# A change to a kernel

A Trainium2 kernel in raw Bass. Each change is traced through the code before it is run; then its result is given, and at the end why.

## The inputs

From the reference program:

~~~python
kernel_name = 'mk_recurrent_d1_jaxref_r4_60df3b'
~~~

The reference program's inputs, by name, type and shape:

~~~text
L0_attn_x: float32 [8, 512, 256]
L0_attn_w_q: float32 [256, 256]
L0_attn_w_k: float32 [256, 256]
L0_attn_w_v: float32 [256, 256]
L0_ffn_wqkv: float32 [2, 256, 1536]
L0_ffn_q_scale: float32 [2, 64]
L0_ffn_k_scale: float32 [2, 64]
L0_ffn_wo: float32 [2, 512, 256]
L0_ffn_ln_g: float32 [2, 256]
L0_ffn_ln_b: float32 [2, 256]
L0_ffn_w1: float32 [2, 256, 1364]
L0_ffn_b1: float32 [2, 1364]
L0_ffn_w2: float32 [2, 682, 256]
L0_ffn_b2: float32 [2, 256]
~~~

## The kernel

This version passes the check below. Parts that the changes do not touch are left out, as marked.

~~~python
from contextlib import ExitStack
import numpy as np
import concourse.bass as bass
from concourse import mybir
ALU = mybir.AluOpType
ACT = mybir.ActivationFunctionType
AX = mybir.AxisListType
F32 = mybir.dt.float32
F32R = mybir.dt.float32r
BF16 = mybir.dt.bfloat16
P = 128
B, N, D = 8, 512, 256
TT = N // P
KD = D // P
HEADS, DH = 8, 64
INNER = HEADS * DH
HID = int(D * 4 * 2 / 3)
HFULL = HID // P
HREM = HID - HFULL * P
HT = HFULL + 1
W1T = 2 * HFULL + 1
GATE0 = 64
LAYERS = 2
# ... lines 24 to 30 left out
SILU = "silu_and_others"
# ... lines 32 to 40 left out
def along(ap, n):
    return ap.unsqueeze(2).broadcast_to([ap.shape[0], ap.shape[1], n])
def up32(n):
    return (n + 31) // 32 * 32
class Weights:
    def __init__(self, ctx, nc, io):
        def sb(name, shape, dt=F32):
            return ctx.enter_context(nc.sbuf_tensor("w_" + name, shape, dt))
        self.io = io
# ... lines 50 to 57 left out
        self.w2_hi = sb("w2_hi", [P, HT, D], F32R)
        place = up32(nc.sbuf_base)
        self.w2_lo = sb("w2_lo", [P, HT, D], F32R)
        self.w2_raw = nc.alloc_sbuf_tensor_at("w_w2_raw", [P, HT, D], F32, offset=place)
        self.gcol = sb("g", [P, LAYERS, KD])
        self.bcol = sb("b", [P, LAYERS, KD])
        self.b1raw = sb("b1raw", [P, LAYERS, W1T])
        self.b1col = sb("b1", [P, LAYERS, W1T])
        self.b2col = sb("b2", [P, LAYERS, KD])
        self.cosT = sb("cos", [P, LAYERS, TT, 2, DH])
        self.sinT = sb("sin", [P, LAYERS, TT, 2, DH])
        self.maskT = sb("mask", [P, 2 * P], BF16)
        names = ("wq_in0 wq_in1 w1_in small tabs w1pad w2pad wo_in wo_hi wo_lo w2_in w2_hi w2_lo b1pad wq_hi wq_lo w1_hi w1_lo b1_ps b1_sb").split()
        self.S = {n: ctx.enter_context(nc.semaphore("w_" + n)) for n in names}
    def load_wqkv(self, sp, layer, stage):
        for k in range(KD):
            sp.dma_start(stage[:, k, :], self.io["wqkv"][layer, k * P:(k + 1) * P]).then_inc(self.S[f"wq_in{k}"], 16)
    def load_w1(self, sp, layer, stage):
        w1 = self.io["w1"][layer].rearrange("(k p) n -> p k n", p=P)
# ... lines 77 to 81 left out
    def load_wo(self, sp, layer):
        sp.dma_start(self.wo_raw[:, :, :], self.io["wo"][layer].rearrange("(k p) n -> p k n", p=P)).then_inc(self.S["wo_in"], 16)
    def load_w2(self, sp, layer):
        sp.dma_start(self.w2_raw[:, 0:HFULL, :], self.io["w2"][layer, 0:HFULL * P].rearrange("(k p) n -> p k n", p=P)).then_inc(self.S["w2_in"], 16)
        sp.dma_start(self.w2_raw[0:HREM, HFULL, :], self.io["w2"][layer, HFULL * P:HID]).then_inc(self.S["w2_in"], 16)
    def load_small(self, sp, scl, scls):
        io, small = self.io, self.S["small"]
        sp.dma_start(self.maskT[:, :], io["fmask"]).then_inc(small, 16)
        sp.wait_ge(self.S["b1pad"], 1)
        for l in range(LAYERS):
            sp.dma_start(self.cosT[:, l], io["fcos"]).then_inc(small, 16)
            sp.dma_start(self.sinT[:, l], io["fsin"]).then_inc(small, 16)
            for j, n in enumerate(("q_scale", "k_scale")):
                row = io[n][l:l + 1, :]
                sp.dma_start(scl[:, l, j, :], row.broadcast_to([P, DH])).then_inc(small, 16)
                for s in range(2):
                    sp.dma_start(scls[:, l, j, s * DH // 2:(s + 1) * DH // 2],
                                 row[:, (1 - s) * DH // 2:(2 - s) * DH // 2].broadcast_to([P, DH // 2])).then_inc(small, 16)
            for dst, n in ((self.gcol, "ln_g"), (self.bcol, "ln_b"), (self.b2col, "b2")):
                sp.dma_start(dst[:, l, :], io[n][l].rearrange("(k p) -> p k", p=P), allow_slow_non_contiguous=True).then_inc(small, 16)
            b1 = io["b1"][l]
            for s in range(2):
                full = b1[s * HID:s * HID + HFULL * P].rearrange("(j p) -> p j", p=P)
                sp.dma_start(self.b1raw[:, l, s * HFULL:(s + 1) * HFULL], full, allow_slow_non_contiguous=True).then_inc(small, 16)
                rest = b1[s * HID + HFULL * P:(s + 1) * HID].rearrange("(p j) -> p j", j=1)
                sp.dma_start(self.b1raw[s * GATE0:s * GATE0 + HREM, l, 2 * HFULL:W1T], rest, allow_slow_non_contiguous=True).then_inc(small, 16)
    SMALL = 16 * (1 + LAYERS * (2 + 2 * 3 + 3 + 4))
# ... lines 109 to 111 left out
    def high_w1(self, act, layer, stage, k):
        act.wait_ge(self.S["w1_in"], 64 * (layer + 1))
        act.wait_ge(self.S["small"], self.SMALL)
# ... lines 115 to 118 left out
    def low_w1(self, dve, layer, stage, k):
        dve.wait_ge(self.S["w1_hi"], KD * layer + k + 1)
        dve.scalar_tensor_tensor(out=self.w1_lo[:, k, :], in0=stage[:, k, :], scalar=self.gcol[:, layer, k:k + 1],
                                 in1=self.w1_hi[:, k, :].bitcast(F32), op0=ALU.mult, op1=ALU.subtract).then_inc(self.S["w1_lo"], 1)
# ... lines 123 to 128 left out
    def w2_parts(self, layer):
        return ((slice(0, P), slice(0, HT)),) if layer == 0 else ((slice(0, P), slice(0, HFULL)), (slice(0, HREM), slice(HFULL, HT)))
# ... lines 131 to 140 left out
    def b1_products(self, pe, layer, stage, ps):
        pe.wait_ge(self.S["w1_in"], 64 * (layer + 1))
        pe.wait_ge(self.S["small"], self.SMALL)
# ... lines 144 to 150 left out
def attention_block(nc, outer, io, W, xT, ident, identb, ones, epsc):
    ctx = ExitStack()
    with ctx:
# ... lines 154 to 160 left out
        stage_q = sb("aw_stage", [P, KD, 3 * INNER])
        wraw = stage_q[:, 0, :].rearrange("p (k n) -> p k n", k=3 * KD)
# ... lines 163 to 165 left out
        cosT, sinT, x_in = (tables[:, j * TT * D:(j + 1) * TT * D].rearrange("p (t d) -> p t d", t=TT) for j in range(3))
        stage1 = tables[:, 0:KD * W1T * P].rearrange("p (k n) -> p k n", k=KD)
        scl = sb("a_scl", [P, LAYERS, 2, DH])
        scls = sb("a_scls", [P, LAYERS, 2, DH])
        maskT = sb("a_mask", [P, N], BF16)
        stats = sb("a_stats", [P, TT, 6])
        mv = sb("a_mv", [P, TT, 2])
        spare = sb("a_spare", [P, 1])
        lnv = sb("a_lnv", [P, TT])
        rstd = sb("a_rstd", [P, TT])
        xn = sb("a_xn", [P, TT, D])
        hhi = sb("a_hhi", [P, KD, N], F32R)
        hlo = sb("a_hlo", [P, KD, N], F32R)
        raw = sb("a_raw", [P, 2, QKW])
        t2 = sb("a_t2", [P, 2, QKW])
        rot = sb("a_rot", [P, TT, QKW])
        V = sb("a_v", [P, TT, D])
        QK = sb("a_qk", [P, 2 * KD, N])
        Pr = sb("a_p", [P, TT, N])
        PT = sb("a_pt", [P, TT, N])
        nb = sb("a_nb", [P, TT])
        sums = sb("a_sums", [P, TT])
        rinv = sb("a_rinv", [P, TT])
        O = sb("a_o", [P, TT, D])
        ring = [pb("a_ring0"), pb("a_ring1")]
        psT = pb("a_psT")
        psS = [pb("a_psS0"), pb("a_psS1")]
        psP = [pb("a_psP0"), pb("a_psP1")]
        psO = pb("a_psO")
        w_bank = (ring[0], ring[1], psT)
        qkT_bank = (psT, psP[0])
        names = ("id_in id_bf consts w_in c_in w_tr w_hi w_lo x_in0 bn agg lnv rstd xn xT_ps xT_hi xT_sb xT_lo "
                 "proj_ps proj_sb t2_done t1_done rot_done qkT_ps qkT_sb s_ps m_bias exp_done "
                 "rinv_done pT_ps pT_sb o_ps o_sb out_dma").split()
        S = {n: sem(n) for n in names}
        block = ctx.enter_context(nc.Block())
        x_v = io["x"].rearrange("b (t p) d -> b p t d", p=P)
        s_v = io["s"].rearrange("b (t p) d -> b p t d", p=P)
        w_scale = (1.0 / 16, 1.0, 1.0)
        assert D == 256
        TILES = 2 * TT
        def pipeline(e, step):
            step(0, True, False)
            with e.Fori(1, B - 1) as i:
                step(i, True, True)
            step(B - 1, True, True)
            step(B, False, True)
        def has_next(i, front):
            return front and not (isinstance(i, int) and i == B - 1)
        WS = W.S
        @block.sync
        def _(sp):
            sp.dma_start(x_in[:, :, :], x_v[0]).then_inc(S["x_in0"], 16)
            for j, w in enumerate(("wq", "wk", "wv")):
                if j == 0:
                    sp.dma_start(ident[:, :], io["ident"]).then_inc(S["id_in"], 16)
                sp.dma_start(wraw[:, KD * j:KD * (j + 1), :], io[w].rearrange("(k p) d -> p k d", p=P)).then_inc(S["w_in"], 16)
# ... lines 223 to 238 stand in the diff
                if isinstance(i, int) and i == B - 1:
                    W.load_w1(sp, 0, stage1)
            pipeline(sp, step)
            sp.wait_ge(S["out_dma"], 16 * (B + 1))
# ... lines 243 to 253 stand in the diff
                        ge(pool, S["proj_sb"], TILES * i + t + 1)
                        ge(pool, S["rot_done"], TT * i + t - 1)
                        src = raw[:, t % 2, :].rearrange("p (q c s) -> p q c s", q=2, s=2)
                        dst = t2[:, t % 2, :].rearrange("p (q c s) -> p q c s", q=2, s=2)
# ... lines 258 to 263 stand in the diff
            act.preload_act_table_set(NLE)
            def proj(i, t):
                n = TILES * i + t
                ge(act, S["proj_ps"], n + 1)
                if t < TT:
                    ge(act, S["rot_done"], TT * i + t - 1)
                    act.activation(raw[:, t % 2, :], ring[t % 2][:, :], ACT.Copy).then_inc(S["proj_sb"], 1)
                else:
                    act.activation(V[:, t - TT, :], ring[t % 2][:, 0:D], ACT.Copy).then_inc(S["proj_sb"], 1)
            def norm(i):
                ge(act, S["agg"], i + 1)
                act.activation(lnv[:, :], mv[:, :, 1], ACT.Ln, bias=epsc[:, 0:1]).then_inc(S["lnv"], 1)
                ge(act, S["lnv"], i + 1)
                act.activation(rstd[:, :], lnv[:, :], ACT.Exp, scale=-0.5).then_inc(S["rstd"], 1)
            def high(i):
                ge(act, S["xT_ps"], i + 1)
                for k in (1, 0):
                    act.activation(hhi[:, k, :], ring[k][:, :], ACT.Copy).then_inc(S["xT_hi"], 1)
            def copy_x(i):
                ge(act, S["xT_lo"], KD * i + 1)
                act.activation(xT[:, bass.ds(i, 1), X1:X1 + N], ring[1][:, :].unsqueeze(1), ACT.Copy).then_inc(S["xT_sb"], 1)
            def softmax(i, t):
                w = (t + 1) * P
# ... lines 287 to 298 left out
            def step(i, front, back):
                if front:
                    high(i)
                if back:
# ... lines 303 to 305 left out
                if back:
                    softmax(i, 1)
                if not front:
                    W.high_wqkv(act, 0, stage_q, 0)
                if back:
# ... lines 311 to 313 left out
                if back:
# ... lines 315 to 317 left out
                if not front:
                    W.high_wqkv(act, 0, stage_q, 1)
                if back:
# ... lines 321 to 323 left out
                if back:
# ... lines 325 to 327 left out
                if back:
# ... lines 329 to 331 left out
                if back:
# ... lines 333 to 336 left out
                    W.high_wo(act, 0)
                    W.high_w2(act, 0)
                if front:
                    qk_evac(i, 0)
                    qk_evac(i, 1)
                    proj(i, TT)
                    qk_evac(i, 2)
                    proj(i, TT + 1)
                    qk_evac(i, 3)
                    proj(i, TT + 2)
                    proj(i, TT + 3)
            act.wait_ge(S["consts"], 1)
            norm(0)
            for j in range(3):
                act.wait_ge(S["w_tr"], j + 1)
                act.activation(whi[:, :, j * D:(j + 1) * D], w_bank[j][:, :].rearrange("p (k o) -> p k o", k=KD), ACT.Copy,
                               scale=w_scale[j]).then_inc(S["w_hi"], 1)
            pipeline(act, step)
        @block.vector
        def _(dve):
            dve.memset(epsc[:, :], EPS).then_inc(S["consts"], 1)
            dve.memset(ones[:, :], 1.0 / D)
            dve.memset(xT[:, :, X1 - 1], 0.0)
# ... lines 360 to 366 stand in the diff
                    dve.bn_stats(stats[:, t, :], x_in[:, t, :]).then_inc(S["bn"], 1)
            def moments(i):
                ge(dve, S["bn"], TT * (i + 1))
                dve.memset(spare[:, :], 0.0)
                for t in range(TT):
                    last = dve.bn_aggr(mv[:, t, :], stats[:, t, :])
                last.then_inc(S["agg"], 1)
            def normal(i):
                ge(dve, S["rstd"], i + 1)
                for t in range(TT):
                    last = dve.tensor_scalar(xn[:, t, :], x_in[:, t, :], mv[:, t, 0:1], rstd[:, t:t + 1], ALU.subtract, ALU.mult)
                last.then_inc(S["xn"], 1)
            def low(i):
                ge(dve, S["xT_ps"], i + 1)
                for k in (1, 0):
                    ge(dve, S["xT_hi"], KD * i + KD - k)
                    dve.tensor_tensor(hlo[:, k, :], ring[k][:, :], hhi[:, k, :].bitcast(F32), ALU.subtract).then_inc(S["xT_lo"], 1)
                dve.tensor_copy(xT[:, bass.ds(i, 1), 0:N], ring[0][:, :].unsqueeze(1)).then_inc(S["xT_sb"], 1)
            def rotate(i, t):
                ge(dve, S["proj_sb"], TILES * i + t + 1)
                r = rot[:, t, :].rearrange("p (q d) -> p q d", q=2)
                tab = cosT[:, t, :].unsqueeze(1).broadcast_to([P, 2, D])
                dve.tensor_tensor(r, raw[:, t % 2, :].rearrange("p (q d) -> p q d", q=2), tab, ALU.mult).then_inc(S["t1_done"], 1)
# ... lines 390 to 403 left out
            def step(i, front, back):
                if back:
# ... lines 406 to 408 left out
                else:
                    dve.wait_ge(S["rot_done"], TT * B)
                    dve.wait_ge(S["xn"], B)
                    dve.wait_ge(S["t2_done"], 2 * TT * B)
                    dve.memset(stage1[:, :, 2 * HFULL * P:], 0.0).then_inc(WS["w1pad"], 1)
                if back:
# ... lines 415 to 425 left out
                if back:
# ... lines 427 to 430 left out
                if back:
                    p_copy(i, 2)
                if front:
                    rotate(i, 1)
                if back:
                    inverse(i, 3)
                    p_copy(i, 3)
                if not front:
                    for k in range(KD):
                        W.low_wqkv(dve, 0, stage_q, k)
                    for k in range(KD):
                        W.low_w1(dve, 0, stage1, k)
                    W.low_wo(dve, 0)
                    W.low_w2(dve, 0)
                    W.b1_columns(dve, 0, psT)
                if front:
                    rotate(i, 2)
                    rotate(i, 3)
            statistics(0)
            moments(0)
            normal(0)
            dve.wait_ge(S["id_in"], 16)
            dve.tensor_copy(identb[:, :], ident[:, :]).then_inc(S["id_bf"], 1)
            for j in range(3):
                dve.wait_ge(S["w_hi"], j + 1)
# ... lines 456 to 467 stand in the diff
                                            wraw[:, KD * j + o, k * P:(k + 1) * P], ident[:, :])
                last.then_inc(S["w_tr"], 1)
            pe.wait_ge(S["id_bf"], 1)
            pe.wait_ge(S["w_lo"], 3)
            def x_transposes(i):
                ge(pe, S["xn"], i + 1)
                for k in range(KD):
                    ge(pe, S["proj_sb"], TILES * i + k - 1 if not isinstance(i, int) or i else 0)
                    for t in range(TT):
                        last = pe.transpose(ring[k][:, t * P:(t + 1) * P], xn[:, t, k * P:(k + 1) * P], ident[:, :])
                last.then_inc(S["xT_ps"], 1)
            def project(i, t):
                c0, w = (0, QKW) if t < TT else (QKW, D)
                tok = slice((t % TT) * P, (t % TT + 1) * P)
                if t < 2:
                    ge(pe, S["xT_lo"], KD * (i + 1))
                    ge(pe, S["xT_sb"], KD * (i + 1))
                else:
                    ge(pe, S["proj_sb"], TILES * i + t - 1)
                m = 0
                for k in range(KD):
                    for a, w_ in ((hhi, whi), (hhi, wlo), (hlo, whi)):
                        last = pe.matmul(ring[t % 2][:, 0:w], a[:, k, tok], w_[:, k, c0:c0 + w], start=(m == 0), stop=(m == 3 * KD - 1))
# ... lines 491 to 522 left out
            def step(i, front, back):
                if front:
                    x_transposes(i)
                if back:
# ... lines 527 to 532 left out
                if back:
# ... lines 534 to 538 left out
                if back:
# ... lines 540 to 543 left out
                if back:
# ... lines 545 to 548 left out
                if back:
# ... lines 550 to 562 left out
def layers_block(nc, outer, io, W, xT, ident, identb, ones, epsc):
    ctx, stack = ExitStack(), ExitStack()
    with ctx, stack:
# ... lines 566 to 574 left out
        cosT, sinT, maskT = W.cosT, W.sinT, W.maskT
        att_place = up32(nc.sbuf_base)
        att = sb("att", [P, 2, B * TT * D])
# ... lines 578 to 600 left out
        U_hi, U_lo = sb("u_hi", [P, HT, N], F32R), sb("u_lo", [P, HT, N], F32R)
# ... lines 602 to 625 left out
        S = {n: sem(n) for n in names}
        WS = W.S
        xs = att[:, :, :].rearrange("p j (b t d) -> p j b t d", b=B, t=TT)
        xs_in = [sem(f"xs_in{b}") for b in range(B)]
        y_of = (psP[:, N:2 * N], psS[:, N:2 * N])
        block = stack.enter_context(nc.Block())
        def columns_of(u):
            return slice(384, 896) if u % 2 else slice(0, 384)
        def heads_of(ap, n):
            return ap.rearrange("p (h d) -> p h d", h=n)
        def pipeline(e, step):
            step(0, 0, None)
            with e.Fori(1, B - 1) as i:
                step(i, 0, 0)
            step(B - 1, 0, 0, True)
            step(B, 1, 0)
            with e.Fori(B + 1, 2 * B) as i:
                step(i, 1, 1)
            step(2 * B, None, 1)
        @block.sync
        def _(sp):
            sp.wait_ge(S["s_ps"], UNITS * B)
            W.load_wqkv(sp, 1, stage)
            sp.wait_ge(S["wo_ps"], B)
            W.load_wo(sp, 1)
            W.load_w1(sp, 1, stage1)
            sp.wait_ge(S["w2_ps"], KD * B)
            W.load_w2(sp, 1)
            sp.wait_ge(S["wo_ps"], LAYERS * B)
            for b in range(B):
                for j, n in enumerate(("x", "s")):
                    sp.dma_start(xs[:, j, b], io[n][b].rearrange("(t p) d -> p t d", p=P)).then_inc(xs_in[b], 16)
            for b in range(B):
                out = io["out"][b].rearrange("(t p) d -> p t d", p=P)
                ge(sp, S["sum_done"], b + 1)
                if b < B - 1:
                    sp.dma_start(out, xs[:, 0, b]).then_inc(S["out_done"], 16)
                else:
                    sp.dma_start(out[:, :, 0:P], xs[:, 0, b, :, 0:P]).then_inc(S["out_done"], 16)
                    ge(sp, S["sum_done"], B + 1)
                    sp.dma_start(out[:, :, P:], xs[:, 0, b, :, P:]).then_inc(S["out_done"], 16)
            sp.wait_ge(S["out_done"], 16 * (B + 1))
        @block.gpsimd
        def _(pool):
# ... lines 670 to 673 left out
            def scale(i, t):
# ... lines 675 to 678 left out
                pool.tensor_tensor(r, r, along(rn[:, t, :], DH), ALU.mult).then_inc(S["rot_done"], 1)
# ... lines 680 to 682 left out
            def u_low(i, j, attn):
                rows = P if j < HFULL else HREM
                ge(pool, S["u_hi"], HT * (i - 1) + j + 1)
                pool.tensor_tensor(U_lo[0:rows, j, :], gate_of(j, attn)[0:rows, :], U_hi[0:rows, j, :].bitcast(F32), ALU.subtract).then_inc(S["u_lo"], 1)
            def step(i, la, lf, last=False):
# ... lines 688 to 697 left out
                if attn:
# ... lines 699 to 703 left out
                    low((i + 1) % B, i + 2)
                if attn and ffn:
                    for j in range(HT):
                        u_low(i, j, attn)
                if attn:
                    for u in range(UNITS):
                        ge(pool, S["rinv_done"], UNITS * i + u + 1)
                        inv = rinv[:, u % 3, :]
                        if u % 2:
                            pr = Pr[u % 3].rearrange("p (g c) -> p g c", g=4)
                            pool.tensor_tensor(pr, pr, along(inv, 2 * P), ALU.mult).then_inc(S["p_done"], 1)
                        else:
                            pr = Pr[u % 3].rearrange("p (h c) -> p h c", h=2)
                            inv = inv.rearrange("p (h t) -> p h t", h=2)
                            pool.tensor_tensor(pr[:, :, P:2 * P], pr[:, :, P:2 * P], inv[:, :, 0:1].broadcast_to([P, 2, P]), ALU.mult)
                            pool.tensor_tensor(pr[:, :, 2 * P:], pr[:, :, 2 * P:], inv[:, :, 1:2].broadcast_to([P, 2, 2 * P]), ALU.mult).then_inc(S["p_done"], 1)
# ... lines 720 to 722 left out
        def _(act):
            act.preload_act_table_set(NLE)
# ... lines 725 to 748 left out
            def gelu(i, j, l, attn):
                u = i - 1
                ge(act, S["w1_ps"], HT * u + j + 1)
                if j >= 4:
                    ge(act, S["u_lo"], HT * u + j - 3)
# ... lines 754 to 759 left out
            def u_high(i, j, attn):
                rows = P if j < HFULL else HREM
                ge(act, S["u_done"], HT * (i - 1) + j + 1)
                act.activation(U_hi[0:rows, j, :], gate_of(j, attn)[0:rows, :], ACT.Copy).then_inc(S["u_hi"], 1)
# ... lines 764 to 767 left out
            def silu(n):
                b, c = n // KD, n % KD
                ge(act, S["y_ps"], n + 1)
                act.activation(xT[:, b, c * X1:c * X1 + N], y_of[n % 2], ACT.Silu).then_inc(S["silu_done"], 1)
# ... lines 772 to 774 left out
            def softmax(i, u, ffn):
                ge(act, S["pT_ps"], UNITS * i + u - 2)
                if ffn and u < 2:
                    ge(act, S["u_lo"], HT * (i - 1) + 2 * u + 4)
# ... lines 779 to 782 left out
                        ge(act, S["m_bias"], 2 * (UNITS * i + u) + g // 2 + 1)
                    last = act.activation(Pr[u % 3][:, g * 2 * P + c0:(g + 1) * 2 * P], ps[:, g * 2 * P + c0:(g + 1) * 2 * P], ACT.Exp,
                                          bias=nb[:, u % 3, g:g + 1], scale=-1.0, accum_out=sums[:, u % 3, g:g + 1])
                last.then_inc(S["exp_done"], 1)
            def step(i, la, lf, last=False):
                attn, ffn = la is not None, lf is not None
                turn = attn and ffn and la != lf
                def square():
                    ge(act, S["d_done"], i)
                    act.activation(sqF[:, :, :], dF, ACT.Square).then_inc(S["sqF_done"], 1)
                def inverse_deviation():
                    ge(act, S["var_ps"], i)
                    act.activation(rstdF[:, :], psF[:, N:2 * N], ACT.Ln, bias=epsc[:, 0:1]).then_inc(S["lnF_done"], 1)
                    ge(act, S["lnF_done"], i)
                    act.activation(psF[:, 0:N], rstdF[:, :], ACT.Exp, scale=-0.5).then_inc(S["rstdF_done"], 1)
                def high_f():
                    ge(act, S["hn_done"], i)
                    act.activation(fhi[:, :, :], dF, ACT.Copy).then_inc(S["f_hi"], 1)
                if not attn:
                    act.preload_act_table_set(SILU)
                    for n in range(9):
                        silu(n)
                    square()
# ... lines 806 to 819 stand in the diff
                    evacuate(i, 0)
                    if ffn:
                        square()
                    evacuate(i, 1)
                if attn and ffn:
                    inverse_deviation()
                if attn:
                    evacuate(i, 2)
                if ffn:
                    high_f()
                if attn:
                    evacuate(i, 3)
                    inverse_norm(i, 3)
                for j in range(HT):
                    if ffn:
                        gelu(i, j, lf, attn)
                    if ffn and j:
                        u_high(i, j - 1, attn)
                    if attn and j < TT:
                        q_evac(i, j)
                    if attn and j == 1:
                        high((i + 1) % B, i + 2)
                    if turn and j == TT:
                        W.high_wo(act, 1)
                if attn:
                    act.preload_act_table_set(NLE)
                    if ffn:
                        u_high(i, HT - 1, attn)
# ... lines 848 to 864 left out
        def _(dve):
# ... lines 866 to 870 left out
            def rotate(i, t, l, between=None):
                n = TT * i + t
                for j in range(2):
# ... lines 874 to 876 left out
                    bank, own = proj_of[(3 * t + j) % 4], slice(j * INNER, (j + 1) * INNER)
                    dve.tensor_tensor(heads_of(rot[:, t, own], HEADS), heads_of(bank, HEADS),
                                      cosT[:, l, t, j, :].unsqueeze(1).broadcast_to([P, HEADS, DH]), ALU.mult)
                    src = bank.rearrange("p (h s d) -> p h s d", h=HEADS, s=2)
                    dst = t2[t % 2][:, own].rearrange("p (h s d) -> p h s d", h=HEADS, s=2)
                    tab = sinT[:, l, t, j, :].rearrange("p (s d) -> p s d", s=2)
                    for s in range(2):
                        last = dve.tensor_tensor(dst[:, :, s, :], src[:, :, 1 - s, :], tab[:, s, :].unsqueeze(1).broadcast_to([P, HEADS, DH // 2]), ALU.mult)
# ... lines 885 to 887 left out
                dve.tensor_reduce(ssq[:, t, 0, :], sq[t % 2].rearrange("p (h d) -> p h d", d=DH), AX.X, ALU.add).then_inc(S["ssq_done"], 1)
                ge(dve, S["ssq_done"], n + 1)
                dve.tensor_reduce(lnq[:, t, :], ssq[:, t].rearrange("p a c -> p c a"), AX.X, ALU.max).then_inc(S["clamped"], 1)
            def gated(i, j, l, attn):
                ge(dve, S["gelu_done"], HT * (i - 1) + j + 1)
                gate, value = hidden_of[j % 2]
                u = gate_of(j, attn)
                if j < HFULL:
                    dve.scalar_tensor_tensor(out=u, in0=value, scalar=b1col[:, l, j:j + 1], in1=u,
                                             op0=ALU.add, op1=ALU.mult).then_inc(S["u_done"], 1)
                else:
                    dve.scalar_tensor_tensor(out=u[0:HREM, :], in0=gate[0:HREM, :], scalar=b1col[0:HREM, l, 2 * HFULL:W1T],
                                             in1=u[0:HREM, :], op0=ALU.add, op1=ALU.mult).then_inc(S["u_done"], 1)
            def u_low(i, j, attn):
                rows = P if j < HFULL else HREM
                ge(dve, S["u_hi"], HT * (i - 1) + j + 1)
                dve.tensor_tensor(U_lo[0:rows, j, :], gate_of(j, attn)[0:rows, :], U_hi[0:rows, j, :].bitcast(F32), ALU.subtract).then_inc(S["u_lo"], 1)
            def add_ffn(i, c, l):
                ge(dve, S["w2_ps"], KD * (i - 1) + c + 1)
                xk = xT[:, bass.ds(i - 1 - B * l, 1), c * X1:c * X1 + N]
                dve.scalar_tensor_tensor(out=xk, in0=down_of[c].unsqueeze(1), scalar=b2col[:, l, c:c + 1], in1=xk,
                                         op0=ALU.add, op1=ALU.add).then_inc(S["x_ffn"], 1)
            def combine(b, few=slice(0, KD)):
                n = b + few.start + 1
                ge(dve, S["silu_done"], KD * b + few.stop)
                ge(dve, xs_in[b], 32)
                g = xT[:, b, 0:2 * X1].rearrange("p (k c) -> p k c", k=KD)[:, few, 0:N].rearrange("p k (t d) -> p k t d", t=TT)
                x, s = (xs[:, j, b].rearrange("p t (k d) -> p k t d", k=KD)[:, few] for j in range(2))
                dve.tensor_tensor(g, g, s, ALU.mult).then_inc(S["prod_done"], 1)
                ge(dve, S["prod_done"], n)
                dve.tensor_tensor(x, g, x, ALU.add).then_inc(S["sum_done"], 1)
# ... lines 919 to 937 left out
                ge(dve, S["o_hi"], PAIRS * i + pair + 1)
                dve.tensor_tensor(OT_lo[:, pair, :], ring[pair % 2][:, :], OT_hi[:, pair, :].bitcast(F32), ALU.subtract).then_inc(S["o_lo"], 1)
            def k_evac(i, t):
                ge(dve, S["kT_ps"], TT * i + t + 1)
                dve.tensor_copy(KT[:, :, t * P:(t + 1) * P], psS[:, 512:1024].rearrange("p (a c) -> p a c", c=P)).then_inc(S["kT_sb"], 1)
            def step(i, la, lf, last=False):
                attn, ffn = la is not None, lf is not None
                turn = attn and ffn and la != lf
                def less_mean():
                    ge(dve, S["h_ready"], i)
                    ge(dve, S["mean_ps"], i)
                    for k in range(KD):
                        last = dve.tensor_tensor(dF[:, k], dF[:, k], psF[:, 0:N], ALU.subtract)
                    last.then_inc(S["d_done"], 1)
                def sum_squares():
                    ge(dve, S["sqF_done"], i)
                    dve.tensor_tensor(sqF[:, 0, :], sqF[:, 0, :], sqF[:, 1, :], ALU.add).then_inc(S["sq_sum"], 1)
                def normalize():
                    ge(dve, S["rstdF_done"], i)
                    ge(dve, S["d_done"], i)
                    for k in range(KD):
                        last = dve.tensor_tensor(dF[:, k], dF[:, k], psF[:, 0:N], ALU.mult)
                    last.then_inc(S["hn_done"], 1)
# ... lines 961 to 968 stand in the diff
                    combine(2)
                    combine(3)
                    gated(i, 0, lf, attn)
                    combine(4)
                    for j in range(1, HT):
                        gated(i, j, lf, attn)
                        u_low(i, j - 1, attn)
# ... lines 976 to 983 stand in the diff
                if attn:
                    rotate(i, 0, la, less_mean if ffn else None)
                if attn and ffn:
                    sum_squares()
                if attn:
                    rotate(i, 1, la)
                if attn and ffn:
                    normalize()
                if attn:
                    rotate(i, 2, la)
                    rotate(i, 3, la)
                for j in range(HT):
                    if ffn:
                        gated(i, j, lf, attn)
                    if attn and j < TT:
                        k_evac(i, j)
                if turn:
                    ge(dve, S["u_done"], HT * i)
                    dve.memset(stage1[:, :, 2 * HFULL * P:], 0.0).then_inc(WS["w1pad"], 1)
                    W.low_wo(dve, 1)
                if attn:
                    for u in range(UNITS + 3):
                        if u < UNITS:
# ... lines 1007 to 1028 left out
                if attn:
                    ge(dve, S["wo_ps"], i + 1)
                    for k in range(KD):
                        xk = xT[:, bass.ds(i - B * la, 1), k * X1:k * X1 + N]
                        dve.tensor_tensor(xk, xk, psF[:, k * N:(k + 1) * N].unsqueeze(1), ALU.add).then_inc(S["x_attn"], 1)
# ... lines 1034 to 1036 left out
                    h = h_view(xT, i - B * la)
                    dve.tensor_tensor(rstdF[:, :].unsqueeze(1), h[:, 0:1, :], h[:, 1:2, :], ALU.add).then_inc(S["h_sum"], 1)
                    dve.tensor_scalar(dF, h, 1.0, None, ALU.mult).then_inc(S["h_ready"], 1)
            pipeline(dve, step)
        @block.tensor
        def _(pe):
# ... lines 1043 to 1063 left out
            def hidden(i, j, attn):
# ... lines 1065 to 1069 left out
                if j >= 2:
                    ge(pe, S["u_done"], HT * u + j - 1)
# ... lines 1072 to 1079 left out
            def down(i, c, tiles):
                for k in tiles:
                    if c == 0:
                        ge(pe, S["u_lo"], HT * (i - 1) + k + 1)
                    for m, (w, u) in enumerate(((W.w2_hi, U_hi), (W.w2_hi, U_lo), (W.w2_lo, U_hi))):
                        last = pe.matmul(down_of[c], w[:, k, c * P:(c + 1) * P], u[:, k, :], start=(k == 0 and m == 0), stop=(k == HT - 1 and m == 2))
                if HT - 1 in tiles:
                    last.then_inc(S["w2_ps"], 1)
# ... lines 1088 to 1097 left out
            def scores(i, u):
# ... lines 1099 to 1105 left out
                for tt in range(2):
                    t = half * 2 + tt
                    c0 = 0 if t else P
                    for par in range(2):
                        rows = slice(par * DH, (par + 1) * DH)
                        last = pe.matmul(ps[:, par * 512 + tt * 2 * P + c0:par * 512 + (tt + 1) * 2 * P], QT[rows, pair, t * P:(t + 1) * P],
                                         KT[rows, pair, max(t - 1, 0) * P:(t + 1) * P], start=True, stop=True, skip_group_check=True)
# ... lines 1113 to 1125 left out
            def values(i, pair, ffn):
# ... lines 1127 to 1134 left out
                for t in range(TT):
                    w = 2 * P if t < TT - 1 else P
                    for par in range(2):
                        rows, h = slice(par * DH, (par + 1) * DH), 2 * pair + par
                        last = pe.matmul(ring[pair % 2][rows, t * P:t * P + w], V[:, t, h * DH:(h + 1) * DH], PT[:, par, t * 2 * P:t * 2 * P + w],
                                         start=(t == 0), stop=(t == TT - 1), skip_group_check=True)
                last.then_inc(S["o_ps"], 1)
            def turned_back(n):
                b, c = n // KD, n % KD
                ge(pe, S["x_ffn"], KD * (B + b) + (c + 1 if b == B - 1 else KD))
                ge(pe, S["silu_done"], n - 1)
                for t in range(TT):
                    last = pe.transpose(y_of[n % 2][:, t * P:(t + 1) * P], xT[:, b, c * X1 + t * P:c * X1 + (t + 1) * P], ident[:, :])
                last.then_inc(S["y_ps"], 1)
            def output(i, pairs):
                for a in pairs:
                    ge(pe, S["o_lo"], PAIRS * i + a + 1)
                    for c in range(KD):
                        for m, (w, o) in enumerate(((W.wo_hi, OT_hi), (W.wo_hi, OT_lo), (W.wo_lo, OT_hi))):
                            last = pe.matmul(psF[:, c * N:(c + 1) * N], w[:, a, c * P:(c + 1) * P], o[:, a, :],
                                             start=(a == 0 and m == 0), stop=(a == PAIRS - 1 and m == 2))
                if PAIRS - 1 in pairs:
                    last.then_inc(S["wo_ps"], 1)
            def step(i, la, lf, last=False):
                attn, ffn = la is not None, lf is not None
                turn = attn and ffn and la != lf
                if not attn:
# ... lines 1162 to 1180 stand in the diff
                    pe.wait_ge(WS["wq_lo"], KD * LAYERS)
                if attn:
                    project(i, 0)
                if attn and ffn:
                    mean(i)
                if attn:
                    project(i, 1)
                if attn and ffn:
                    variance(i)
                if attn:
                    project(i, 2)
                    project(i, 3)
                for j in range(HT):
                    if ffn:
                        hidden(i, j, attn)
                    if attn and j < TT:
                        transposes(i, j)
                if attn:
                    scores(i, 0)
                    if ffn:
                        ge(pe, S["u_done"], HT * (i - 1) + HFULL)
                    scores(i, 1)
                if ffn:
                    ge(pe, S["x_attn"], KD * i)
                    down(i, 0, range(0, 4))
                if attn:
                    for u in range(2, UNITS + 3):
                        if u < UNITS:
                            scores(i, u)
                        if ffn and u in (2, 4):
                            down(i, 0, range(3 + u // 2, 4 + u // 2))
# ... lines 1212 to 1215 left out
                        if ffn and u == UNITS - 1:
                            ge(pe, S["exp_done"], UNITS * i + UNITS - 1)
                            down(i, 1, range(0, 3))
                        if ffn and u == UNITS:
                            down(i, 1, range(3, 5))
                        if ffn and u == UNITS + 1:
                            down(i, 1, range(5, HT))
                        if turn and u == UNITS + 1:
                            W.b1_products(pe, 1, stage1, psS[:, N:2 * N])
                    if turn:
                        pe.wait_ge(WS["wo_lo"], LAYERS)
# ... lines 1227 to 1229 left out
                    if turn:
                        pe.wait_ge(WS["w1_lo"], KD * LAYERS)
                        pe.wait_ge(WS["w2_lo"], LAYERS)
            pe.wait_ge(WS["wq_lo"], KD)
            pe.wait_ge(WS["w1_lo"], KD)
            pe.wait_ge(WS["wo_lo"], 1)
            pe.wait_ge(WS["w2_lo"], 1)
            pipeline(pe, step)
        stack.close()
def build(nc, io):
    with ExitStack() as ctx:
        xT = ctx.enter_context(nc.sbuf_tensor("xT", [P, B, XW], F32))
# ... lines 1242 to 1245 left out
        W = Weights(ctx, nc, io)
        attention_block(nc, ctx, io, W, xT, ident, identb, ones, epsc)
        layers_block(nc, ctx, io, W, xT, ident, identb, ones, epsc)
def shape_constants():
# ... lines 1250 to 1257 left out
    half = np.arange(0, DH, 2, dtype=f)
    inv = (f(1.0) / np.power(f(10000.0), half / f(DH))).astype(f)
    fr = pos[:, None] * inv[None, :]
    fr = np.concatenate([fr, fr], axis=-1)
    base = (half + f(0.4 * DH)) / f(1.4 * DH)
# ... lines 1263 to 1266 left out
    sign = np.concatenate([-np.ones(DH // 2, f), np.ones(DH // 2, f)])
    fcos = np.stack([f(-QK_SCALE) * (c * xs), c / xs], axis=1)
    fsin = np.stack([f(-QK_SCALE) * (s * xs * sign), s / xs * sign], axis=1)
    def rows(a):
# ... lines 1271 to 1277 left out
    return dict(acos=rows(acos), asin=rows(asin), fcos=rows(fcos), fsin=rows(fsin), amask=amask, fmask=fmask, ident=np.eye(P, dtype=f))
# ... lines 1279 to 1281 left out
def kernel(**inputs):
# ... lines 1283 to 1287 left out
    arrays, io = {}, {}
# ... lines 1289 to 1292 left out
    for key, a in arrays.items():
        io[key[3:]] = nc.dram_tensor(key, a.shape, mybir.dt.from_np(a.dtype), kind="ExternalInput").ap()
    io["s"] = nc.dram_tensor("scratch_s", (B, N, D), F32, kind="Internal").ap()
    io["out"] = nc.dram_tensor("out_dram", (B, N, D), F32, kind="ExternalOutput").ap()
    build(nc, io)
    r = _run(nc, [arrays], core_ids=[0])
    return r.results[0]["out_dram"]
~~~

## The check

Each version is built for the chip and then run in the instruction-level simulator with its race detector on. The run must end, and the outputs must be finite and agree with the reference within bounds. A version can fail by a data race, a semaphore race, a deadlock, NaN or inf, wrong values, a read of memory that it has not written, or a refusal by the build. The simulator fills memory that was never written with NaN and refuses most reads of bytes that still belong to an earlier tile. The race detector takes semaphore waits and drains, with what follows from them, as order. Queue order serves between TensorE's matmuls and transposes, except in the row-tile case below; on another engine it does not order a compute instruction's write after an earlier compute instruction's read, whatever the distance. It also counts as data races, when nothing orders them, two engines on one PSUM bank and 32-partition quadrant, reads included; two matmuls from different row tiles of one tiling mode into one bank and quadrant; and two Pool instructions in which different Q7 cores both read or both write the same 16 partitions, the cores being counted from each operand's start partition. A wait on an engine's compute instruction covers its earlier compute instructions. Most reads of SBUF or PSUM bytes last written under another tensor's name are refused, padding included.

## Change 1, to the kernel above

~~~diff
--- before.py
+++ after.py
@@ -223,16 +223,19 @@
             sp.dma_start(cosT[:, :, :], io["acos"]).then_inc(S["c_in"], 16)
             sp.dma_start(sinT[:, :, :], io["asin"]).then_inc(S["c_in"], 16)
             sp.dma_start(maskT[:, :], io["amask"]).then_inc(S["c_in"], 16)
-            W.load_small(sp, scl, scls)
-            W.load_wo(sp, 0)
-            sp.wait_ge(WS["w2pad"], 1)
-            W.load_w2(sp, 0)
-            sp.wait_ge(S["w_tr"], 3)
-            W.load_wqkv(sp, 0, stage_q)
+            def layer_weights():
+                W.load_small(sp, scl, scls)
+                W.load_wo(sp, 0)
+                sp.wait_ge(WS["w2pad"], 1)
+                W.load_w2(sp, 0)
+                sp.wait_ge(S["w_tr"], 3)
+                W.load_wqkv(sp, 0, stage_q)
             def step(i, front, back):
                 if has_next(i, front):
                     ge(sp, S["xn"], i + 1)
                     sp.dma_start(at(x_in[:, :, :].unsqueeze(1), 0), x_v[bass.ds(i + 1, 1)].rearrange("b p t d -> p b t d")).then_inc(S["x_in0"], 16)
+                if not back:
+                    layer_weights()
                 if back:
                     ge(sp, S["o_sb"], TT * i)
                     sp.dma_start(s_v[bass.ds(i - 1, 1)].rearrange("b p t d -> p b t d"), O[:, :, :].unsqueeze(1)).then_inc(S["out_dma"], 16)
@@ -243,11 +246,12 @@
         @block.gpsimd
         def _(pool):
             pool.wait_ge(S["c_in"], 48)
-            pool.wait_ge(WS["small"], W.SMALL)
-            for l in range(LAYERS):
-                for tab, s in ((W.cosT, scl), (W.sinT, scls)):
-                    rows = tab[:, l].rearrange("p t j d -> p t (j d)")
-                    pool.tensor_tensor(rows, rows, s[:, l].rearrange("p j d -> p (j d)").unsqueeze(1).broadcast_to([P, TT, 2 * DH]), ALU.mult).then_inc(WS["tabs"], 1)
+            def layer_tables():
+                pool.wait_ge(WS["small"], W.SMALL)
+                for l in range(LAYERS):
+                    for tab, s in ((W.cosT, scl), (W.sinT, scls)):
+                        rows = tab[:, l].rearrange("p t j d -> p t (j d)")
+                        pool.tensor_tensor(rows, rows, s[:, l].rearrange("p j d -> p (j d)").unsqueeze(1).broadcast_to([P, TT, 2 * DH]), ALU.mult).then_inc(WS["tabs"], 1)
             def step(i, front, back):
                 if front:
                     for t in range(TT):
@@ -258,6 +262,8 @@
                         tab = sinT[:, t, :].rearrange("p (c s) -> p c s", s=2).unsqueeze(1).broadcast_to([P, 2, D // 2, 2])
                         pool.tensor_tensor(dst[:, :, :, 0], src[:, :, :, 1], tab[:, :, :, 0], ALU.mult).then_inc(S["t2_done"], 1)
                         pool.tensor_tensor(dst[:, :, :, 1], src[:, :, :, 0], tab[:, :, :, 1], ALU.mult).then_inc(S["t2_done"], 1)
+                else:
+                    layer_tables()
             pipeline(pool, step)
         @block.scalar
         def _(act):
@@ -360,7 +366,6 @@
             dve.memset(W.b1raw[:, :, :], 0.0).then_inc(WS["b1pad"], 1)
             dve.memset(W.w2_raw[:, HFULL, :], 0.0).then_inc(WS["w2pad"], 1)
             dve.memset(spare[:, :], 0.0).then_inc(S["out_dma"], 16)
-            dve.wait_ge(S["c_in"], 48)
             def statistics(i):
                 ge(dve, S["x_in0"], 16 * (i + 1))
                 for t in range(TT):
@@ -456,12 +461,13 @@
                 part = slice(j * D, (j + 1) * D)
                 dve.scalar_tensor_tensor(out=wlo[:, :, part], in0=w_bank[j][:, :].rearrange("p (k o) -> p k o", k=KD), scalar=w_scale[j],
                                          in1=whi[:, :, part].bitcast(F32), op0=ALU.mult, op1=ALU.subtract).then_inc(S["w_lo"], 1)
+            dve.wait_ge(S["c_in"], 48)
             pipeline(dve, step)
         @block.tensor
         def _(pe):
             pe.wait_ge(S["id_in"], 16)
-            pe.wait_ge(S["w_in"], 48)
             for j in range(3):
+                pe.wait_ge(S["w_in"], 16 * (j + 1))
                 for k in range(KD):
                     for o in range(KD):
                         last = pe.transpose(w_bank[j][:, k * D + o * P:k * D + (o + 1) * P],
@@ -806,14 +812,17 @@
                     silu(9)
                     act.preload_act_table_set(NLE)
                     inverse_deviation()
+                    act.preload_act_table_set(SILU)
                     high_f()
+                    for n in range(10, 14):
+                        silu(n)
                     for j in range(HT):
                         gelu(i, j, lf, attn)
                         if j:
                             u_high(i, j - 1, attn)
                     u_high(i, HT - 1, attn)
                     act.preload_act_table_set(SILU)
-                    for n in range(10, 2 * B):
+                    for n in range(14, 2 * B):
                         silu(n)
                     return
                 if attn:
@@ -961,8 +970,8 @@
                 if not attn:
                     less_mean()
                     combine(0)
+                    sum_squares()
                     combine(1)
-                    sum_squares()
                     normalize()
                     ge(dve, S["f_hi"], i)
                     dve.tensor_tensor(flo[:, :, :], dF, fhi[:, :, :].bitcast(F32), ALU.subtract).then_inc(S["f_lo"], 1)
@@ -976,8 +985,8 @@
                     u_low(i, HT - 1, attn)
                     combine(5)
                     add_ffn(i, 0, lf)
+                    combine(7, slice(0, 1))
                     combine(6)
-                    combine(7, slice(0, 1))
                     add_ffn(i, 1, lf)
                     combine(7, slice(1, 2))
                     return
@@ -1162,19 +1171,18 @@
                     for n in range(4):
                         turned_back(n)
                     mean(i)
-                    for n in range(4, 9):
+                    for n in range(4, 10):
                         turned_back(n)
                     variance(i)
-                    turned_back(9)
+                    for n in range(10, 14):
+                        turned_back(n)
                     for j in range(HT):
                         hidden(i, j, attn)
                     ge(pe, S["x_attn"], KD * i)
                     down(i, 0, range(HT))
-                    for n in range(10, 14):
-                        turned_back(n)
-                    down(i, 1, range(0, 2))
+                    down(i, 1, range(0, 3))
                     turned_back(14)
-                    down(i, 1, range(2, HT))
+                    down(i, 1, range(3, HT))
                     turned_back(15)
                     return
                 if turn:
~~~

### Trace

1. Hunks in order.
- Sync: the `layer_weights()` loads move into `step` under `if not back` (small, wo_in, w2_in, wq_in, stage_q, w2_raw).
- Pool: the table products (`tabs`) move to `else: layer_tables()`.
- DVE: `dve.wait_ge(S["c_in"], 48)` moves from before `statistics` to just before `pipeline(dve, step)`.
- PE: `pe.wait_ge(S["w_in"], 48)` becomes `pe.wait_ge(S["w_in"], 16 * (j + 1))` inside the j loop.
- Scalar tail: the SILU preload and `silu(10..13)` now come before the gelu loop.
- DVE tail: `sum_squares` comes before `combine(1)`, and `combine(7, slice(0, 1))` comes before `combine(6)`.
- PE tail: `turned_back` 9 and 10..13 come earlier, and `down(i, 1, ...)` is split at 3.

2. Sync deferral: how often does it run? `pipeline` calls step(0, True, False), the Fori with back True, step(7, True, True) and step(8, False, True). `not back` holds only at trip 0, so it runs once. There, `ge(sp, S["xn"], 1)` comes first. `xn` comes from `normal(0)`, which needs x_in0, bn, agg and rstd, and none of these needs a layer weight. `b1pad` and `w2pad` are early DVE memsets. `w_tr` 3 still stands before the stage_q overwrite of wraw. At step 0 no later load is owed to an engine that blocks these. No cycle appears.

3. Pool deferral: `front` is False only at step(8), so `layer_tables` also runs once. It waits for `SMALL`, which was issued at sync step 0. DVE's `stage1` memset waits for `t2_done` 2*TT*B = 64, and Pool supplies that before step 8. scl and scls stay live until the attention block closes. The printed lines do not show the `tabs` waiters. Nothing printed asks for `tabs` before that point.

4. Does moving DVE's `c_in` wait expose the mask or the tables? cosT is read by `rotate`, inside the pipeline and after the new wait. Pool has its own `c_in` 48 wait. PE formerly inherited the order through `id_bf`, which is now signalled before the wait. PE score work first needs rotated q and k, and those follow `rotate` on DVE, after `c_in`. A mask read in the scores would therefore still be ordered. The score lines themselves are left out, but the `qkT` chain implied by the names gives the order.

5. PE weight waits. Who increments `w_in`? The sync loop issues three DMAs, for wq, wk and wv, each with `.then_inc(S["w_in"], 16)`. Between them only the ident DMA is issued, and there is no wait. All three can therefore be in flight on one semaphore. At j = 0, PE waits for >= 16 and transposes `wraw[:, 0..1, ...]`. At j = 1 it waits for 32, and at j = 2 for 48.

6. Can 16 be reached without wq being complete? The Trainium skill's DMA page says a transfer is spread over up to 16 engines, each posting its own +1, and completion is not FIFO per issuing engine. When two in-flight DMAs share a semaphore, a wait for 16·(k+1) can pass early, because the later DMA's increments fill the count. Here ten increments from wq and six from wk satisfy `>= 16` while part of `wraw[:, 0:2]` is still unwritten. The same holds at 32 with wv. Only 48, the full total, is unambiguous. `id_in` is a separate semaphore and says nothing about w_in. Nothing else on PE orders it: before the loop there is only `pe.wait_ge(S["id_in"], 16)`. So two waits can be met by different increments, on every schedule, and at the very start of the program.

7. For contrast, other shared DMA semaphores: `x_in0` issues each next load only after `xn` i+1, so one is in flight at a time. `small` and `c_in` are waited at totals, 16·31 and 48. The wq loads use one semaphore per k, and `xs_in` uses one per b, waited at 32. The w_in waits are partial.

8. Scalar and PE tail at i = 16. `turned_back(13)` waits for `silu_done` 12 and x_ffn KD*(8+6)+2 = 30; fifteen earlier ffn steps gave 30. `silu(10)` follows `high_f`, which needs `hn_done`, which needs `rstdF_done` and so var_ps. PE issues variance before `turned_back(10)`. `square` follows silu(8), which needs y_ps 9, given by `turned_back(8)` before variance. No cycle arises. Do the hidden products write `psP[:, N:2*N]` while silu(12) reads it? The `hidden_of` assignment is left out, so this stays unsettled.

9. DVE tail, first swap: `sum_squares` waits for sqF_done 16, which follows silu(8). By then `combine(1)`'s silu_done 4 is already met. The swap is harmless.

10. DVE tail, second swap: `combine` computes `n = b + few.start + 1`, increments `prod_done` once and waits for `prod_done >= n`. Combines 0 to 5 leave prod_done at 6. `combine(7, slice(0, 1))` now comes seventh. n = 7 + 0 + 1 = 8, its product raises prod_done to 7, and DVE then waits for 8. The next increment belongs to `combine(6)`, later on the same DVE stream. In the old order combine(6) gave 7 with n = 7, and the half combine gave 8 with n = 8. The new order blocks DVE for ever. x_ffn 32, sum_done 7 and the output DMAs never come.

11. `down(i, 1, range(0, 3))` before `turned_back(14)`: x_ffn 31 comes from `add_ffn(i, 0)`, which precedes the stuck combine. The split itself closes.

12. Weighing: two faults stand. The hang of step 10 is certain but lies at the last trip of the second block. The partial `w_in` waits of step 6 are equally independent of schedule and are reached in the first instructions of PE. With the race detector on, they should be reported first, as a wait on one semaphore that increments of several unordered DMAs can meet. If the detector let that pass, the run would end in the deadlock. The forecast is a semaphore race, with the hang as the runner-up.

Verdict before the run: it fails with a semaphore race (chance of passing: 2 in 100).

### Result

The version failed with a semaphore race.

~~~text
SemaphoreRace: PE (I-784) waits for semaphore $123 a_w_in >= 16, which can be met by SP (I-56) (incremented it to 16) and also by SP (I-58) (incremented it to 48): on hardware the wait may pass after either.
~~~

## Trying a fix

Steps 5 and 6 found it: PE's `a_w_in >= 16` ($123, I-784) can be met by I-56, wq, or I-58, wv, which can reach 48. Each matrix needs its own semaphore. Step 10's hang is mended too, and `silu(12)`'s likely shared bank, left open in step 8, is guarded.

~~~diff
--- before.py
+++ after.py
@@ -195,5 +195,5 @@
         w_bank = (ring[0], ring[1], psT)
         qkT_bank = (psT, psP[0])
-        names = ("id_in id_bf consts w_in c_in w_tr w_hi w_lo x_in0 bn agg lnv rstd xn xT_ps xT_hi xT_sb xT_lo "
+        names = ("id_in id_bf consts w_in0 w_in1 w_in2 c_in w_tr w_hi w_lo x_in0 bn agg lnv rstd xn xT_ps xT_hi xT_sb xT_lo "
                  "proj_ps proj_sb t2_done t1_done rot_done qkT_ps qkT_sb s_ps m_bias exp_done "
                  "rinv_done pT_ps pT_sb o_ps o_sb out_dma").split()
@@ -220,5 +220,5 @@
                 if j == 0:
                     sp.dma_start(ident[:, :], io["ident"]).then_inc(S["id_in"], 16)
-                sp.dma_start(wraw[:, KD * j:KD * (j + 1), :], io[w].rearrange("(k p) d -> p k d", p=P)).then_inc(S["w_in"], 16)
+                sp.dma_start(wraw[:, KD * j:KD * (j + 1), :], io[w].rearrange("(k p) d -> p k d", p=P)).then_inc(S[f"w_in{j}"], 16)
             sp.dma_start(cosT[:, :, :], io["acos"]).then_inc(S["c_in"], 16)
             sp.dma_start(sinT[:, :, :], io["asin"]).then_inc(S["c_in"], 16)
@@ -468,5 +468,5 @@
             pe.wait_ge(S["id_in"], 16)
             for j in range(3):
-                pe.wait_ge(S["w_in"], 16 * (j + 1))
+                pe.wait_ge(S[f"w_in{j}"], 16)
                 for k in range(KD):
                     for o in range(KD):
@@ -986,6 +986,6 @@
                     combine(5)
                     add_ffn(i, 0, lf)
+                    combine(6)
                     combine(7, slice(0, 1))
-                    combine(6)
                     add_ffn(i, 1, lf)
                     combine(7, slice(1, 2))
@@ -1177,4 +1177,5 @@
                     for n in range(10, 14):
                         turned_back(n)
+                    pe.wait_ge(S["silu_done"], 14)
                     for j in range(HT):
                         hidden(i, j, attn)
~~~

Each `w_in` semaphore now has one DMA and is waited for at its full 16. `combine(6)` again supplies count 7 of `prod_done` and `sum_done`, which sync's output of batch 6 needs as well. The wait for `silu_done` 14 closes no cycle: `silu(13)` needs only transposes and variance that PE issued earlier. The risks are a left-out use of `w_in`, and the left-out mask and bank lines that the moved waits touch. Chance of passing: 80 in 100.

The patched version passed the check.

The run confirms that one semaphore per load cures the fault; it was not on a chip. No run tested the `combine` swap-back or the added wait alone. That wait rests on a guess at the left-out `hidden_of`, is likely more order than needed, and gives up overlap of `hidden(0)` with `silu(13)`. "needs only transposes and variance" is false: `silu(13)` also follows `high_f`, which waits for DVE's `hn_done`, behind `combine(1)` and its `xs_in`.

## Why change 1 failed

The Trainium skill's DMA page decides it: a load's increments are single steps from up to 16 engines that finish independently, so with loads in flight on one semaphore only the full total shows what has landed. Before the change PE waited for all 48. A chip could transpose unfinished weights (not run); that page reports stale reads in this pattern.

The hang's rule: a count names a position on the stream, so reordered combines break it.

The trace in hindsight. Steps 5 and 6 decided it. Step 5 is false in one detail, "Between them only the ident DMA is issued": that load is issued at j = 0 before wq, so nothing stands between the three.
Step 10's second fault recounts correctly, but its last sentence is too broad: combines 0 to 5 raise `sum_done` to 6, so the output DMAs of b = 0 to 5 are issued, and only those of b = 6 and 7 never come. No run shows this hang.
Step 4 rested on left-out score lines; the patched version keeps the moved `c_in` wait and passed. Step 8's `hidden_of` doubt stays open, because the patched version passed with a wait for `silu_done` 14 in front of the hidden products, and no run shows that this wait is needed.

To carry over. When one wait for the total of several DMAs is split into partial waits, check whether those DMAs can be in flight together on one semaphore; if they can, a partial wait does not show which data has landed, but the full total, or a semaphore per DMA, does.
